# A change to a kernel

A Trainium2 kernel in raw Bass. Each change is traced through the code before it is run; then its result is given, and at the end why.

## The inputs

The reference program's inputs, by name, type and shape:

~~~text
x: float32 [64, 256, 256]
adj: float32 [256, 256]
L0_gnn_W1: float32 [256, 512]
L0_gnn_W2: float32 [512, 1024]
L0_gnn_W3: float32 [1024, 256]
L1_gnn_W1: float32 [256, 128]
L1_gnn_b1: float32 [128]
L1_gnn_W2: float32 [128, 256]
L1_gnn_b2: float32 [256]
~~~

## The kernel

This version passes the check below. Parts that the changes do not touch are left out, as marked.

~~~python
from contextlib import ExitStack
import concourse.bass as bass
from concourse import mybir
F32 = mybir.dt.float32
ALU = mybir.AluOpType
ACT = mybir.ActivationFunctionType
AX = mybir.AxisListType
P = 128
N = 256
NB = N // P
LAST = N - 2
C0 = 16
# ... lines 13 to 25 stand in the diff
SLOTS2 = 8
LEVELS = 4
NEAR = 1e-12
DEFLATE = 0.45 * 8 * 2.0 ** -24 / 2 ** 0.5
def gnn_spectral_kernel(nc, x, adj, g_w1, g_w2, g_w3, s_w1, s_b1, s_w2, s_b2, out):
# ... lines 31 to 40 left out
    with ExitStack() as ctx:
        def sb(name, shape):
            return ctx.enter_context(nc.sbuf_tensor(name, shape, F32))
# ... lines 44 to 50 left out
        cut = sb("cut", [P, KS])
        cut0 = sb("cut0", [P, C0])
        points0 = sb("points0", [P, C0])
        cnt0 = sb("cnt0", [P, C0])
        found0 = sb("found0", [P, NB, 4])
        index = sb("index", [P, NB])
# ... lines 57 to 60 left out
        v2 = sb("v2", [P, F])
        c1 = sb("c1", [P, 1])
        c2 = sb("c2", [P, F])
        mhalf = sb("mhalf", [P, NB])
# ... lines 65 to 71 stand in the diff
        A = sb("A", [P, NB, N])
        tmp = sb("tmp", [P, NB, N])
        QT = sb("QT", [P, NB, N])
        V = sb("V", [P, NB, N])
# ... lines 76 to 91 left out
        root_s = sb("root_s", [P, 2])
        sc = sb("sc", [P, 12])
        Eb = sb("Eb", [P, N])
        Db = sb("Db", [P, N])
# ... lines 96 to 105 stand in the diff
        lo = sb("lo", [P, NB])
        step = sb("step", [P, 1])
        lam = sb("lam", [P, NB])
        ext = sb("ext", [P, 8])
# ... lines 110 to 120 stand in the diff
        early = sb("early", [P, 2 * N])
# ... lines 122 to 132 stand in the diff
        lev = sb("lev", [P, 6, NB, 16])
        sgn = sb("sgn", [P, 4, NB])
        thr = sb("thr", [P, 2])
        T = sb("T", [P, NB, N])
# ... lines 137 to 181 left out
        diag_ready, diag_rows, tri_v, sturm_v, vec_v = sem("diag_ready"), sem("diag_rows"), sem("tri_v"), sem("sturm_v"), sem("vec_v")
# ... lines 183 to 188 left out
        w_ready, ln2_p, bias_rows = sem("w_ready"), sem("ln2_p"), sem("bias_rows")
        unit, evac, x1_ready, x1_saved = sem("unit"), sem("evac"), sem("x1_ready"), sem("x1_saved")
        ln2_v, h2_ready = sem("ln2_v"), sem("h2_ready")
        turned, turned_saved, projected, proj_saved = (
# ... lines 193 to 199 stand in the diff
        def blocks(k0):
# ... lines 201 to 215 stand in the diff
        NU = len(UNITS)
        AT = {n: i for i, n in enumerate(UNITS)}
        SIZE = {"agg": 4, "hid": 4, "agg2": 4, "hid2": 8, "g3": 16, "res": 4}
        PARTS = {"agg": 1, "hid": 1, "agg2": 1, "hid2": 2, "g3": 4, "res": 1}
# ... lines 220 to 234 stand in the diff
            return [i for i, m in slot if m == (2 if UNITS[i][0] == "hid" else SIZE[UNITS[i][0]]) - 1]
        @block.sync
        def _(sp):
            sp.dma_start(adj_sb[:, :, :], adj.rearrange("(b p) n -> p b n", p=P)).then_inc(load_adj, 16)
# ... lines 239 to 242 left out
            sp.dma_start(c2[:, :], s_b2.rearrange("(o n) -> o n", o=1).to_broadcast([P, F])).then_inc(load_w, 16)
            def load(dst, sems, pair):
                for j in range(2):
                    sp.dma_start(dst[:, j, :, :], xrows[bass.ds(2 * pair + j, 1), :, :, :]
                                 .rearrange("o p b f -> p (o b) f")).then_inc(sems[j], 16)
            def save_pair(pair):
                sp.wait_ge(x1_ready, 2 * pair + 3)
                for j in range(2):
                    sp.dma_start(x1rows[bass.ds(2 * pair + j, 1), :, :, :].rearrange("o p b f -> p (o b) f"),
# ... lines 252 to 257 left out
            with sp.Fori(0, PAIRS - 2) as t:
# ... lines 259 to 264 left out
            def load_one(b, slot):
                sp.dma_start(xin[:, slot, :, :], x1rows[bass.ds(b, 1), :, :, :]
                             .rearrange("o p b f -> p (o b) f")).then_inc(load_x1[slot], 16)
            def store_one(b, slot):
                sp.wait_ge(fin_ready, b + 2)
                sp.dma_start(outrows[bass.ds(b, 1), :, :, :].rearrange("o p b f -> p (o b) f"),
# ... lines 271 to 275 left out
            with sp.Fori(0, B // SLOTS2 - 1) as t:
# ... lines 277 to 282 left out
        def _(pool):
# ... lines 284 to 289 left out
            for i, value in enumerate((-1.0 / F, 1.0 / F, LN_EPS, -1.0)):
                pool.memset(coef[:, i, :], value).then_inc(consts, 1)
            for i, first in enumerate(FROM_ONE):
                pool.memset(primer[:, i:i + 1], 0.0).then_inc(first, 1)
            pool.wait_ge(consts, 10)
            pool.affine_select(out=ident[:, :, :], in_=ident[:, :, :], compare_op=ALU.not_equal, fill=1.0, base=0,
                               pattern=[[P, NB], [-1, N]], channel_multiplier=1).then_inc(consts, 1)
            pool.affine_select(out=below[:, :, :], in_=below[:, :, :], compare_op=ALU.is_gt, fill=0.0, base=0,
                               pattern=[[P, NB], [-1, N]], channel_multiplier=1).then_inc(consts, 1)
            pool.iota(cut[:, :], pattern=[[1, KS]], base=1, channel_multiplier=0,
                      allow_small_or_imprecise_dtypes=True).then_inc(consts, 1)
            pool.iota(cut0[:, :], pattern=[[1, C0]], base=1, channel_multiplier=C0,
                      allow_small_or_imprecise_dtypes=True).then_inc(consts, 1)
            pool.iota(index[:, :], pattern=[[P, NB]], base=0, channel_multiplier=1,
                      allow_small_or_imprecise_dtypes=True).then_inc(consts, 1)
            pool.wait_ge(consts, CONSTS)
            def keep_reflector(k, b0):
                pool.wait_ge(v_ready, k + 1)
                pool.tensor_copy(Eb[:, bass.ds(k, 1)], sc[:, 4:5])
                pool.tensor_copy(V[:, b0:NB, bass.ds(k, 1)].squeeze(2), v[:, b0:NB]).then_inc(v_saved, 1)
# ... lines 310 to 326 left out
                pool.wait_ge(load_xr[j], 16 * pair + 16)
                pool.wait_ge(evac, NU * pair + AT["res", j, 0] + 2)
                pool.tensor_tensor(xres[:, j, :, :], xres[:, j, :, :], res[:, j, :, :], ALU.add).then_inc(x1_ready, 1)
# ... lines 330 to 336 stand in the diff
                        if s in LN_AT:
                            ln_minus_mean(t + 1, LN_AT.index(s))
                        if s - 2 in LN_AT:
                            ln_scale(t + 1, LN_AT.index(s - 2))
# ... lines 341 to 346 left out
            for l in range(TREE):
# ... lines 348 to 350 left out
                pool.affine_select(out=first_halves, in_=whole, compare_op=ALU.is_ge, fill=0.0, base=-half,
# ... lines 352 to 354 left out
                pool.affine_select(out=first_halves, in_=first_halves, compare_op=ALU.is_ge, fill=0.0,
                                   base=2 * half - 1, pattern=[[2 * half, P // (2 * half)], [0, half]],
# ... lines 357 to 359 left out
            for l in range(TREE):
                pool.tensor_tensor(crossed[:, l, :, :], gramV[:, :, :],
                                   halves[:, l, :].unsqueeze(1).to_broadcast([P, 2, P]), ALU.mult).then_inc(crossed_s, 1)
            with pool.Fori(WITH_STEPS, PAIRS - 1) as t:
# ... lines 364 to 380 left out
            with pool.Fori(0, PAIRS) as t:
# ... lines 382 to 384 left out
        def _(act):
# ... lines 386 to 418 left out
                    act.wait_ge(x1_ready, 2 * pair + j + 1)
                act.activation(dst.rearrange("p a n -> p (a n)"), ring[i % 4][:, :],
                               ACT.Relu if stage in ("hid", "hid2") else ACT.Copy).then_inc(evac, 1)
# ... lines 422 to 429 stand in the diff
                        step_root(k, columns(k0))
                        for i in completed(work_beside[s - 1][1]) if s else []:
                            evacuate(t, i)
                        for j, at in enumerate(LN_AT):
                            if 0 <= s - at < 6 and (s - at) % 2 == 0:
                                LN[(s - at) // 2](t + 1, j)
                        for i in completed(work_beside[s][0]):
                            evacuate(t, i)
                    for i in completed(work_beside[-1][1]):
# ... lines 439 to 463 left out
            def pair_body(pair, more, joins=False):
                for f, (i, part, parts) in enumerate(FRAGS):
# ... lines 466 to 473 left out
            with act.Fori(WITH_STEPS, FIRST_ROUND) as t:
                pair_body(t, True)
            pair_body(FIRST_ROUND, True, True)
            with act.Fori(FIRST_ROUND + 1, PAIRS - 2) as t:
# ... lines 478 to 507 left out
            with act.Fori(0, B // SLOTS2 - 1) as t:
# ... lines 509 to 513 left out
        def _(dve):
            count = [0]
            def link(ins):
                count[0] += 1
                ins.then_inc(setup_v, 1)
                dve.wait_ge(setup_v, count[0])
# ... lines 520 to 528 left out
            link(dve.tensor_reduce(small[:, 0, :], A[:, :, :], AX.X, ALU.add))
            link(dve.tensor_tensor(tmp[:, :, :], adjT[:, :, :], adj_sb[:, :, :], ALU.add))
            link(dve.tensor_reduce(small[:, 1, :], tmp[:, :, :], AX.X, ALU.add))
            link(dve.tensor_tensor(small[:, 1, :], small[:, 1, :], small[:, 0, :], ALU.subtract))
            dve.tensor_scalar(small[:, 2, :], small[:, 1, :], 1e-30, None, ALU.max).then_inc(deg_ready, 1)
            dve.wait_ge(deg_root, 1)
            link(dve.reciprocal(small[:, 4, :], small[:, 3, :]))
# ... lines 536 to 552 left out
            def householder(k, k0, bl):
                b0, c0 = bl[0], columns(k0)
                def done(i):
                    dve.wait_ge(house_v, HOUSE * k + i + 1)
                def at(ins):
                    ins.then_inc(house_v, 1)
                half, inv_len, h_, beta, inv_h, head, scaled, uq, turn_w = (sc[:, i:i + 1] for i in range(1, 10))
                square, length = root_s[:, 0:1], root_s[:, 1:2]
                here = bass.ds(k + 1, 1)
                alpha = xr[:, here]
                done(0)
                dve.wait_ge(xrow, k + 1)
                at(dve.tensor_copy(xr[:, c0:N], p_x[:, c0:N]))
                done(1)
# ... lines 567 to 569 left out
                at(ins)
                at(dve.tensor_scalar(half, alpha, 0.0, 0.5, ALU.is_ge, ALU.subtract))
                dve.wait_ge(root, k + 1)
                at(dve.reciprocal(inv_len, length))
                done(3)
                at(dve.tensor_tensor(scaled, length, half, ALU.mult))
                at(dve.tensor_tensor(uq, square, half, ALU.mult))
                done(6)
                dve.wait_ge(v_saved, k + 1)
                at(dve.scalar_tensor_tensor(beta, inv_len, uq, scaled, ALU.mult, ALU.add))
                done(7)
                dve.scalar_tensor_tensor(qcol[:, b0:NB], A[:, b0:NB, here].squeeze(2), beta, pc[:, b0:NB],
                                         ALU.mult, ALU.add).then_inc(q_ready, 1)
                dve.scalar_tensor_tensor(v[:, b0:NB], ident[:, b0:NB, here].squeeze(2), beta, xc[:, b0:NB],
                                         ALU.mult, ALU.add).then_inc(v_ready, 1)
                at(dve.tensor_scalar(h_, alpha, beta, beta, ALU.add, ALU.mult))
                at(dve.tensor_scalar(head, alpha, beta, None, ALU.add))
                at(dve.tensor_scalar(alpha, alpha, beta, None, ALU.add))
                done(8)
                at(dve.reciprocal(inv_h, h_))
                done(11)
                dve.wait_ge(v_ready, k + 1)
                at(dve.tensor_scalar(vn[:, b0:NB], v[:, b0:NB], inv_h, -1.0, ALU.mult, ALU.mult))
                dve.wait_ge(q_ready, k + 1)
                at(dve.tensor_scalar(qn[:, b0:NB], qcol[:, b0:NB], inv_h, -1.0, ALU.mult, ALU.mult))
                dve.wait_ge(qrow, k + 1)
                at(dve.scalar_tensor_tensor(prods[:, NB - 1, c0:N], p_q[:, c0:N], 1.0, xr[:, c0:N],
                                            ALU.mult, ALU.mult, accum_out=uq))
                done(13)
                at(dve.scalar_tensor_tensor(col[:, b0:NB], vn[:, b0:NB], p_q[:, here],
                                            A[:, b0:NB, here].squeeze(2), ALU.mult, ALU.add))
                done(14)
                at(dve.tensor_scalar(turn_w, uq, inv_h, inv_h, ALU.mult, ALU.mult))
                done(16)
                at(dve.scalar_tensor_tensor(w[:, b0:NB], v[:, b0:NB], turn_w, qn[:, b0:NB], ALU.mult, ALU.add))
                done(17)
                at(dve.scalar_tensor_tensor(col[:, b0:NB], w[:, b0:NB], head, col[:, b0:NB], ALU.mult, ALU.add))
                done(18)
                dve.tensor_tensor(xc[:, b0:NB], col[:, b0:NB], below[:, b0:NB, here].squeeze(2),
# ... lines 609 to 612 left out
                at(ins)
                done(19)
                for b in bl:
                    ins = dve.scalar_tensor_tensor(A[:, b, c0:N], xr[:, c0:N], w[:, b:b + 1], A[:, b, c0:N],
                                                   ALU.mult, ALU.add)
# ... lines 618 to 624 stand in the diff
            for k in TAIL:
                householder(k, k, range(NB - 1, NB))
            dve.wait_ge(house_v, HOUSE * LAST + 1)
            dve.tensor_tensor(tmp[:, :, :], A[:, :, :], ident[:, :, :], ALU.mult).then_inc(diag_ready, 1)
            dve.wait_ge(diag_rows, 1)
            link(dve.tensor_copy(Db[:, :], p_q[:, 0:N]))
# ... lines 631 to 633 left out
            link(dve.tensor_tensor(ne2[:, :], Eb[:, :], Eb[:, :], ALU.mult))
            link(dve.tensor_scalar(ne2[:, :], ne2[:, :], 1e-30, -1.0, ALU.max, ALU.mult))
# ... lines 636 to 639 left out
            link(dve.tensor_tensor(tmp[:, 0, :], Db[:, :], pad[:, :], ALU.subtract))
            link(dve.tensor_tensor(tmp[:, 1, :], Db[:, :], pad[:, :], ALU.add))
            link(dve.tensor_reduce(ext[:, 0:1], tmp[:, 0, :], AX.X, ALU.min))
            link(dve.tensor_reduce(ext[:, 1:2], tmp[:, 1, :], AX.X, ALU.max))
            link(dve.tensor_tensor(ext[:, 2:3], ext[:, 1:2], ext[:, 0:1], ALU.subtract))
            link(dve.tensor_scalar(ext[:, 3:4], ext[:, 2:3], 5e-4, 1e-6, ALU.mult, ALU.add))
            link(dve.tensor_tensor(ext[:, 4:5], ext[:, 0:1], ext[:, 3:4], ALU.subtract))
# ... lines 647 to 693 stand in the diff
                link(dve.scalar_tensor_tensor(dgs[:, :], gramV[:, a, :], 1.0, ident[:, 0, 0:P], ALU.mult, ALU.mult,
                                              accum_out=dg[:, a:a + 1]))
            link(dve.tensor_scalar(dg[:, 0:2], dg[:, 0:2], 0.5, 1e-36, ALU.mult, ALU.max))
            link(dve.reciprocal(dg[:, 2:4], dg[:, 0:2]))
# ... lines 698 to 702 left out
            for q in range(4):
                for a in range(NB):
                    ins = dve.tensor_scalar(flat(tmp), ps[q][:, :], index[:, a:a + 1], None, ALU.is_le, ALU.add,
                                            accum_out=found0[:, a, q:q + 1])
                    link(ins)
# ... lines 708 to 735 stand in the diff
            dve.wait_ge(t_saved, JOINS)
            lam_all = lam[:, :].unsqueeze(1).to_broadcast([P, N, NB])
# ... lines 738 to 769 stand in the diff
            link(dve.tensor_reduce(gmin[:, :], gam[:, :, :].rearrange("p i a -> p a i"), AX.X, ALU.min))
            for b in range(NB):
                link(dve.tensor_scalar(hot[:, b, :], gam[:, :, b], gmin[:, b:b + 1], None, ALU.is_equal))
            link(dve.tensor_scalar(pad[:, :], Eb[:, :], -1.0, None, ALU.mult))
            link(dve.memset(mul_up[:, :, :], 0.0))
            link(dve.memset(mul_dn[:, :, :], 0.0))
            for b in range(NB):
                link(dve.tensor_tensor(mul_up[:, b, 0:N - 1], Rfb[:, 0:N - 1, b], pad[:, 0:N - 1], ALU.mult))
                link(dve.tensor_tensor(mul_dn[:, b, 1:N], Rfb[:, 0:N - 1, NB + b][:, ::-1], pad[:, 0:N - 1], ALU.mult))
            for b in range(NB):
                link(dve.tensor_tensor_scan(up[:, b, ::-1], mul_up[:, b, ::-1], hot[:, b, ::-1], 0.0, ALU.mult, ALU.add))
                link(dve.tensor_tensor_scan(dn[:, b, :], mul_dn[:, b, :], hot[:, b, :], 0.0, ALU.mult, ALU.add))
            link(dve.tensor_tensor(Z[:, :, :], up[:, :, :], dn[:, :, :], ALU.add))
            link(dve.tensor_tensor(Z[:, :, :], Z[:, :, :], hot[:, :, :], ALU.subtract))
            link(dve.tensor_tensor(Zsq[:, :, :], Z[:, :, :], Z[:, :, :], ALU.mult))
            dve.tensor_reduce(nrm[:, 0, :], Zsq[:, :, :], AX.X, ALU.add).then_inc(z_root_in, 1)
            dve.wait_ge(z_root, 1)
            link(dve.reciprocal(nrm[:, 2, :], nrm[:, 1, :]))
# ... lines 788 to 790 left out
            for b in range(NB):
                link(dve.tensor_tensor(T[:, b, :], ident[:, b, :], Db[:, :], ALU.mult))
# ... lines 793 to 798 left out
            for b in range(NB):
                link(dve.tensor_scalar(delta[:, b, :], lamrow[:, :], lam[:, b:b + 1], None, ALU.subtract))
            link(dve.tensor_tensor(tmp[:, :, :], delta[:, :, :], delta[:, :, :], ALU.mult))
            link(dve.tensor_scalar(tmp[:, :, :], tmp[:, :, :], NEAR, None, ALU.add))
            link(dve.reciprocal(winv[:, :, :], tmp[:, :, :]))
# ... lines 804 to 807 left out
            for n in range(REFINE):
                dve.wait_ge(gram, 2 * n + 1)
                link(dve.tensor_copy(flat(up), ps[2][:, :]))
                dve.tensor_tensor(flat(R), flat(ident), ps[1][:, :], ALU.subtract).then_inc(tz_ready, 1)
# ... lines 812 to 825 left out
            for level in range(LEVELS, -1, -1):
                nodes = 2 ** level
                size = N // nodes
                mass = lev[:, 0, :, 0:nodes]
                link(dve.tensor_reduce(mass, Zsq[:, :, :].rearrange("p a (m s) -> p a m s", s=size), AX.X, ALU.add))
                link(dve.tensor_reduce(sgn[:, 0, :], mass, AX.X, ALU.max))
                link(dve.tensor_tensor(mass, mass, sgn[:, 0, :].unsqueeze(2).to_broadcast([P, NB, nodes]),
                                       ALU.is_equal))
                t1, t2 = lev[:, 1, :, 0:nodes], lev[:, 2, :, 0:nodes]
                if level == LEVELS:
                    link(dve.tensor_tensor(t1, Z[:, :, 0:N:size], mass, ALU.mult))
                    link(dve.tensor_reduce(sgn[:, 1, :], t1, AX.X, ALU.add))
# ... lines 838 to 840 left out
                m = size // 2
                link(dve.tensor_tensor(t1, Z[:, :, m - 1:N:size], Eabs[:, m - 1:N:size].unsqueeze(1)
                                       .to_broadcast([P, NB, nodes]), ALU.mult))
                link(dve.tensor_tensor(t2, Z[:, :, m:N:size], Eb[:, m - 1:N:size].unsqueeze(1)
                                       .to_broadcast([P, NB, nodes]), ALU.mult))
                link(dve.tensor_tensor(t1, t1, t2, ALU.add))
                link(dve.tensor_tensor(t1, t1, mass, ALU.mult))
                link(dve.tensor_reduce(sgn[:, 1, :], t1, AX.X, ALU.add))
                link(dve.tensor_scalar(sgn[:, 2, :], sgn[:, 1, :], 0.0, 2.0, ALU.is_lt, ALU.mult))
# ... lines 850 to 852 left out
                link(dve.tensor_tensor(sgn[:, 2, :], sgn[:, 2, :], sgn[:, 3, :], ALU.subtract))
# ... lines 854 to 867 left out
            link(dve.tensor_reduce(usum[:, :], U[:, :, :], AX.X, ALU.add))
            for b in range(NB):
                link(dve.tensor_scalar(shift[:, b, :], c2[:, :], usum[:, b:b + 1], None, ALU.mult))
            def statistics(j, slot, turn):
                dve.wait_ge(load_x1[slot], 16 * turn + 16)
# ... lines 873 to 881 left out
            def save_spec(pair, j):
                dve.wait_ge(spectral, 2 * pair + j + 1)
                dve.tensor_tensor(spec[:, j, :, :],
                                  p2[j][1][:, NB * HS:2 * NB * HS].rearrange("p (a d) -> p a d", a=NB),
                                  floor.unsqueeze(1).to_broadcast([P, NB, HS]), ALU.max).then_inc(spec_saved, 1)
# ... lines 887 to 893 left out
            def body(pair, q, more, turn):
# ... lines 895 to 898 left out
                if more:
                    after = (q + 2) % (SLOTS2 // 2)
                    dve.wait_ge(ln2_v, 4 * NB * (pair + 2))
                    for j in range(2):
                        statistics(j, 2 * after + j, turn + (q + 2) // (SLOTS2 // 2))
# ... lines 904 to 923 left out
            with dve.Fori(0, B // SLOTS2 - 1) as t:
# ... lines 925 to 929 left out
        def _(pe):
# ... lines 931 to 937 left out
            def row(dst, col, bl):
                for b in bl:
                    ins = pe.transpose(dst[:, P * b:P * b + P], col(b).to_broadcast([P, P]), ident[:, 0, 0:P])
# ... lines 941 to 943 left out
            def group(dst, terms):
                return [(dst, a, b, n == 0, n == len(terms) - 1) for n, (a, b) in enumerate(terms)]
            def unit_matmuls(i):
# ... lines 947 to 949 left out
                if stage == "agg":
                    return sum([group(half[f], [(h[:, j, b, P * f:P * f + P], weightT[:, b, :]) for b in range(NB)])
# ... lines 952 to 954 left out
                if stage == "agg2":
                    return sum([group(half[c], [(hid[:, j, b, P * (2 * q + c):P * (2 * q + c) + P], weightT[:, b, :])
                                                for b in range(NB)]) for c in range(2)], [])
                if stage == "hid2":
                    return sum([group(half[c], [(w2[:, d, P * (2 * q + c):P * (2 * q + c) + P], agg2T[:, j, d, :])
                                                for d in range(H1B)]) for c in range(2)], [])
                if stage == "g3":
                    return sum([group(half[m], [(hid2T[:, j, d, P * m:P * m + P], w3[:, d, :]) for d in range(H2B)])
                                for m in range(NB)], [])
                return sum([group(half[m], [(weightT[:, b, P * m:P * m + P], g3[:, j, b, :]) for b in range(NB)])
                            for m in range(NB)], [])
            BEFORE = {"hid": "agg", "agg2": "hid", "hid2": "agg2", "g3": "hid2", "res": "g3"}
            def unit_waits(pair, i):
                stage, j, _ = UNITS[i]
# ... lines 969 to 971 left out
                else:
                    need = max(n for n, (st, jj, _) in enumerate(UNITS) if st == BEFORE[stage] and jj == j)
                    pe.wait_ge(evac, NU * pair + max(need, i - 4) + 2)
            def work(pair, i, first, last):
                if first == 0:
                    unit_waits(pair, i)
                mms = unit_matmuls(i)
                for dst, a, b, start, stop in mms[first:last]:
                    ins = pe.matmul(dst, a, b, start=start, stop=stop)
                if last == len(mms):
# ... lines 982 to 988 left out
                row(p_x, lambda b: xc[:, b:b + 1], bl).then_inc(xrow, 1)
            def step_q(k, bl):
                pe.wait_ge(q_ready, k + 1)
# ... lines 992 to 1000 stand in the diff
                        step_x(k, bl)
                        for i, m in work_beside[s][0]:
                            work(t, i, m, m + 1)
                        step_q(k, bl)
                        for i, m in work_beside[s][1]:
# ... lines 1006 to 1012 left out
            pe.matmul(p_x[:, 5:6], A[:, NB - 1, N - 2:N - 1].to_broadcast([P, P]), ident[:, NB - 1, N - 1:N],
# ... lines 1014 to 1019 left out
            for n, (b, a) in enumerate(((0, 0), (1, 0), (1, 1))):
                ins = pe.transpose(ps[2][:, P * n:P * n + P], V[:, b, P * a:P * a + P], ident[:, 0, 0:P])
            ins.then_inc(gram_v, 1)
            with pe.Fori(WITH_STEPS, FIRST_ROUND) as t:
# ... lines 1024 to 1026 left out
            for c in range(C0):
                ins = pe.transpose(ps[c // 4][:, P * (c % 4):P * (c % 4) + P], cnt0[:, c:c + 1].to_broadcast([P, P]),
# ... lines 1029 to 1051 left out
            def first_rows(_):
                pe.wait_ge(t_saved, 2 * TREE)
                pe.matmul(ps[0][:, 0:N], Tt[:, 0, 0, :], VT[:, 0:2, :].rearrange("p a n -> p (a n)"), start=True, stop=True).then_inc(t_made, 1)
            def first_applied(_):
# ... lines 1056 to 1060 left out
            def second_rows(_):
                pe.wait_ge(t_saved, 2 * TREE + 2)
                pe.matmul(ps[0][:, 0:N], V[:, 1, P:2 * P], QT[:, 1, :], start=True, stop=True).then_inc(t_made, 1)
            def second_solved(_):
                pe.wait_ge(t_saved, 2 * TREE + 3)
                pe.matmul(ps[0][:, N:2 * N], Tt[:, 0, 1, :], M2[:, :], start=True, stop=True).then_inc(t_made, 1)
            def second_applied(_):
# ... lines 1068 to 1072 left out
            for f in range(len(FRAGS)):
# ... lines 1074 to 1076 left out
                fragment(FIRST_ROUND, f)
            with pe.Fori(FIRST_ROUND + 1, PAIRS - 2) as t:
# ... lines 1079 to 1100 left out
            def ztz(n):
                pe.wait_ge(tz_ready, n + 1)
                product(ps[0], Zt, up).then_inc(gram, 1)
# ... lines 1104 to 1107 left out
            def eigenvectors(_):
# ... lines 1109 to 1111 left out
                pe.matmul(ps[3][:, N:2 * N], c1[:, 0:1].to_broadcast([P, P]), v2[:, :], start=True, stop=True)
                pe.transpose(ps[3][:, 0:P], c1[:, 0:1].to_broadcast([P, P]), ident[:, 0, 0:P]).then_inc(bias_rows, 1)
# ... lines 1114 to 1116 left out
            BETWEEN = dict(zip(range(REFINE_AT, 2 * len(FRAGS), REFINE_EVERY), between))
# ... lines 1118 to 1136 left out
            def second(pair, s, more):
                for j in range(2):
                    pe.wait_ge(turned_saved, 2 * pair + j + 1)
                    run(sum([group(p2[j][1][:, HS * r:HS * r + HS],
                                   [(h2T[:, j, f, P * r:P * r + P], v1[:, f, :]) for f in range(FB)])
                             for r in range(NB)], [])).then_inc(projected, 1)
                for j in range(2):
                    pe.wait_ge(proj_saved, 2 * pair + j + 1)
                    run(sum([group(p2[j][1][:, HS * (NB + m):HS * (NB + m) + HS],
# ... lines 1146 to 1153 left out
                for j in range(2):
                    pe.wait_ge(back_saved, 2 * pair + j + 1)
                    pe.wait_ge(fin_ready, 2 * pair + 1)
                    run(sum([group(p2[j][3][:, F * m:F * m + F], [(backT[:, j, P * m:P * m + P], v2[:, :])])
# ... lines 1158 to 1160 left out
            with pe.Fori(0, PAIRS // 2 - 1) as t:
# ... lines 1162 to 1167 left out
def kernel(**inputs):
# ... lines 1169 to 1174 left out
    for name in _INS:
        a = _np.ascontiguousarray(inputs[name])
        arrays[f"in_{name}_dram"] = a
        args.append(nc.dram_tensor(f"in_{name}_dram", a.shape, _mybir.dt.from_np(a.dtype), kind="ExternalInput").ap())
    for i, (shape, dtype) in enumerate(_OUTS):
        dt = _mybir.dt.from_np(_np.dtype(dtype))
        args.append(nc.dram_tensor(f"out_{i}_dram", shape, dt, kind="ExternalOutput").ap())
# ... lines 1182 to 1184 left out
~~~

## The check

Each version is built for the chip and then run in the instruction-level simulator with its race detector on. The run must end, and the outputs must be finite and agree with the reference within bounds. A version can fail by a data race, a semaphore race, a deadlock, NaN or inf, wrong values, a read of memory that it has not written, or a refusal by the build. The simulator fills memory that was never written with NaN and refuses most reads of bytes that still belong to an earlier tile.

## Change 1, to the kernel above

~~~diff
--- before.py
+++ after.py
@@ -13,13 +13,10 @@
 KS = 20
 ROUNDS = 2
 REFINE = 2
-UNROLL = 15
+ROUNDS_OF = 16
+TWO_WAY = P // ROUNDS_OF
 LN_EPS = 1e-5
 HOUSE = 20
-TURN = 4 * UNROLL + 4
-STURM0 = TURN * ((N - 1) // UNROLL) + 5
-STURM = STURM0 + 4
-VTURN = 3 * UNROLL + 4
 CONSTS = 15
 TREE = 7
 JOINS = 2 * TREE + 5
@@ -65,7 +62,6 @@
         coef = sb("coef", [P, 4, NB])
         tiny = sb("tiny", [P, 1])
         pad = sb("pad", [P, N])
-        guard = sb("guard", [P, 2 * NB])
         adj_sb = sb("adj_sb", [P, NB, N])
         adjT = sb("adjT", [P, NB, N])
         weightT = sb("weightT", [P, NB, N])
@@ -96,10 +92,9 @@
         ne2 = sb("ne2", [P, N])
         Eabs = sb("Eabs", [P, N])
         points = sb("points", [P, NB, KS])
-        piv = sb("piv", [P, UNROLL + 1, NB * KS])
-        negs = sb("negs", [P, UNROLL, NB * KS])
-        nec = sb("nec", [P, UNROLL])
-        pinv = sb("pinv", [P, NB * KS])
+        negs = sb("negs", [P, ROUNDS_OF * 2 * NB * KS])
+        pinv = sb("pinv", [P, 2, NB * KS])
+        meet = sb("meet", [P, 3, NB * KS])
         cnt = sb("cnt", [P, NB * KS])
         below_j = sb("below_j", [P, NB, KS])
         found = sb("found", [P, NB])
@@ -110,11 +105,8 @@
         before_y = sb("before_y", [P, 2 * N])
         Y = before_y[:, :].rearrange("p (n b) -> p n b", b=NB)
         Gn, Rn = before_y[:, 0:N].rearrange("p (a n) -> p a n", a=2), before_y[:, N:2 * N]
-        qc = sb("qc", [P, UNROLL + 1, 2 * NB])
-        rc = sb("rc", [P, UNROLL, 2 * NB])
-        nefc = sb("nefc", [P, UNROLL, 2 * NB])
         shared = sb("shared", [P, 12 * N])
-        NEfb, Qfb, Rfb = (shared[:, 4 * N * i:4 * N * i + 4 * N].rearrange("p (n c) -> p n c", c=2 * NB) for i in range(3))
+        Qfb, Rfb = (shared[:, 4 * N * i:4 * N * i + 4 * N].rearrange("p (n c) -> p n c", c=2 * NB) for i in range(2))
         crossed = shared[:, 0:TREE * N].rearrange("p (l a n) -> p l a n", l=TREE, a=2)
         VT = shared[:, TREE * N + TREE * P:12 * N].rearrange("p (a n) -> p a n", a=3)
         halves = shared[:, TREE * N:TREE * N + TREE * P].rearrange("p (l n) -> p l n", l=TREE)
@@ -122,11 +114,9 @@
         gam = early[:, :].rearrange("p (n b) -> p n b", b=NB)
         M2, Xn = early[:, 0:N], early[:, N:2 * N]
         gmin = sb("gmin", [P, NB])
-        hot = sb("hot", [P, NB, N])
-        mul_up = sb("mul_up", [P, NB, N])
-        mul_dn = sb("mul_dn", [P, NB, N])
-        up = sb("up", [P, NB, N])
-        dn = sb("dn", [P, NB, N])
+        ahead = sb("ahead", [P, 5 * NB * N])
+        hot, mul_up, mul_dn, up, dn = (ahead[:, NB * N * i:NB * N * (i + 1)].rearrange("p (b n) -> p b n", b=NB)
+                                       for i in range(5))
         Z = sb("Z", [P, NB, N])
         Zsq = sb("Zsq", [P, NB, N])
         nrm = sb("nrm", [P, 6, NB])
@@ -193,7 +183,7 @@
             sem("turned"), sem("turned_saved"), sem("projected"), sem("proj_saved"))
         spectral, spec_saved, back, back_saved = sem("spectral"), sem("spec_saved"), sem("back"), sem("back_saved")
         s_out, fin_ready, shifted, stored = sem("s_out"), sem("fin_ready"), sem("shifted"), sem("stored")
-        LN_AT = (2, 8)
+        LN_AT = (1, 5)
         FROM_ONE = (v_saved, house_v, sturm_v, vec_v, evac, x1_ready, fin_ready)
         primer = sb("primer", [P, len(FROM_ONE)])
         block = ctx.enter_context(nc.Block())
@@ -201,15 +191,14 @@
             return range(1 if k0 + 1 >= P else 0, NB)
         def columns(k0):
             return max(k0, P) if k0 + 1 >= P else k0
-        WIDE, LONG, NARROW = (7, 4), (7, 3), (5, 3)
-        GROUPS = [(0, 2, 14, WIDE), (2, 4, 14, WIDE), (4, 6, 14, WIDE), (6, 8, 14, WIDE), (8, 9, 15, LONG),
-                  (9, 11, 18, NARROW), (11, 13, 18, NARROW), (13, 16, 18, NARROW)]
+        GROUPS = [(0, 3, 10, 0.64), (3, 7, 11, 0.64), (7, 10, 12, 0.64), (10, 11, 12, 0.64), (11, 12, 13, 0.64),
+                  (12, 19, 13, 0.62), (19, 21, 14, 0.62)]
         WITH_STEPS = GROUPS[-1][1]
         FIRST_STEP = [sum((b - a) * n for a, b, n, _ in GROUPS[:g]) for g in range(len(GROUPS))]
         TAIL = range(FIRST_STEP[-1] + (GROUPS[-1][1] - GROUPS[-1][0]) * GROUPS[-1][2], LAST)
         PAIRS = B // 2
         REFINE_AT, REFINE_EVERY, TURN_AT, VECTORS_AT = 14, 4, 56, 60
-        FIRST_ROUND = WITH_STEPS + 4
+        FIRST_ROUND = WITH_STEPS + 2
         UNITS = [(s, j, q) for s, parts in
                  (("agg", 1), ("hid", NB), ("agg2", H1B // 2), ("hid2", H2B // 2), ("g3", 1), ("res", 1))
                  for j in range(2) for q in range(parts)]
@@ -220,15 +209,13 @@
         FRAGS = [(i, p, PARTS[st]) for i, (st, _, _) in enumerate(UNITS) for p in range(PARTS[st])]
         WORK = [(i, m, SIZE[st] // (2 if st == "hid" else SIZE[st])) for i, (st, _, _) in enumerate(UNITS)
                 for m in range(2 if st == "hid" else SIZE[st])]
-        def beside(steps, slots):
-            filled = [[[] for _ in slots] for _ in range(steps)]
-            at_slot, room = 0, slots[0]
+        def beside(steps, share):
+            filled = [([], []) for _ in range(steps)]
+            total, done = sum(size for _, _, size in WORK), 0
             for i, m, size in WORK:
-                while room <= 0:
-                    at_slot += 1
-                    room += slots[at_slot % len(slots)]
-                filled[at_slot // len(slots)][at_slot % len(slots)].append((i, m))
-                room -= size
+                step, place = divmod(done * steps / total, 1)
+                filled[int(step)][int(place >= share)].append((i, m))
+                done += size
             return filled
         REFLECTORS_AT = 10
         def completed(slot):
@@ -330,7 +317,7 @@
             for j in range(2):
                 ln_minus_mean(0, j)
                 ln_scale(0, j)
-            for (first, last, steps, slots), k0 in zip(GROUPS, FIRST_STEP):
+            for (first, last, steps, share), k0 in zip(GROUPS, FIRST_STEP):
                 with pool.Fori(first, last) as t:
                     for s in range(steps):
                         keep_reflector(steps * t + (k0 - steps * first) + s, blocks(k0)[0])
@@ -422,8 +409,8 @@
             for j in range(2):
                 for part in LN:
                     part(0, j)
-            for (first, last, steps, slots), k0 in zip(GROUPS, FIRST_STEP):
-                work_beside = beside(steps, slots)
+            for (first, last, steps, share), k0 in zip(GROUPS, FIRST_STEP):
+                work_beside = beside(steps, share)
                 with act.Fori(first, last) as t:
                     for s in range(steps):
                         k = steps * t + (k0 - steps * first) + s
@@ -618,7 +605,7 @@
                 at(ins)
             dve.wait_ge(house_v, 1)
             dve.tensor_tensor(xc[:, :], A[:, :, 0], below[:, :, 0], ALU.mult).then_inc(col_ready, 1)
-            for (first, last, steps, slots), k0 in zip(GROUPS, FIRST_STEP):
+            for (first, last, steps, share), k0 in zip(GROUPS, FIRST_STEP):
                 with dve.Fori(first, last) as t:
                     for s in range(steps):
                         householder(steps * t + (k0 - steps * first) + s, k0, blocks(k0))
@@ -647,47 +634,63 @@
             for b in range(NB):
                 link(dve.tensor_copy(lo[:, b:b + 1], ext[:, 4:5]))
             link(dve.scalar_tensor_tensor(step[:, :], ext[:, 3:4], 2.0, ext[:, 2:3], ALU.mult, ALU.add))
-            def sturm_counts(base, pts, chains, width):
-                W = chains * width
+            sturm = [1]
+            def sturm_counts(pts, W):
+                size = ROUNDS_OF * 2 * W
+                piv = [ahead[:, size * i:size * i + size].rearrange("p (c d w) -> p c d w", c=ROUNDS_OF, d=2)
+                       for i in range(2)]
+                signs = negs[:, 0:size].rearrange("p (c d w) -> p c d w", c=ROUNDS_OF, d=2)
                 def at(ins):
                     ins.then_inc(sturm_v, 1)
-                dve.wait_ge(sturm_v, base)
-                at(dve.tensor_scalar(piv[:, UNROLL, 0:W], pts, Db[:, 0:1], -1.0, ALU.subtract, ALU.mult))
-                at(dve.memset(negs[:, :, 0:W], 0.0))
-                dve.wait_ge(sturm_v, base + 2)
-                at(dve.tensor_scalar(negs[:, 0, 0:W], piv[:, UNROLL, 0:W], 0.0, None, ALU.is_lt))
-                with dve.Fori(0, (N - 1) // UNROLL) as g:
-                    turn = base + 3 + TURN * g
-                    dve.wait_ge(sturm_v, turn)
-                    at(dve.tensor_scalar(nec[:, :], ne2[:, bass.ds(g * UNROLL, UNROLL)], 1.0, None, ALU.mult))
-                    at(dve.tensor_copy(piv[:, 0, 0:W], piv[:, UNROLL, 0:W]))
-                    dve.wait_ge(sturm_v, turn + 2)
-                    at(dve.tensor_tensor(piv[:, 1:UNROLL + 1, 0:W],
-                                         Db[:, bass.ds(g * UNROLL + 1, UNROLL)].unsqueeze(2)
-                                         .to_broadcast([P, UNROLL, W]),
-                                         pts.unsqueeze(1).to_broadcast([P, UNROLL, W]), ALU.subtract))
-                    for c in range(UNROLL):
-                        for a in range(chains):
-                            lane = slice(a * width, a * width + width)
-                            dve.wait_ge(sturm_v, turn + 3 + (4 * c - chains + a + 1 if c else 0))
-                            ins = dve.reciprocal(pinv[:, lane], piv[:, c, lane])
-                            ins.then_inc(sturm_v, 2 // chains)
-                        for a in range(chains):
-                            lane = slice(a * width, a * width + width)
-                            dve.wait_ge(sturm_v, turn + 3 + 4 * c + (a + 1) * 2 // chains)
-                            ins = dve.scalar_tensor_tensor(piv[:, c + 1, lane], pinv[:, lane], nec[:, c:c + 1],
-                                                           piv[:, c + 1, lane], ALU.mult, ALU.add)
-                            ins.then_inc(sturm_v, 2 // chains)
-                    dve.wait_ge(sturm_v, turn + TURN - 1)
-                    at(dve.scalar_tensor_tensor(negs[:, :, 0:W], piv[:, 1:UNROLL + 1, 0:W], 0.0, negs[:, :, 0:W],
-                                                ALU.is_lt, ALU.add))
-                dve.wait_ge(sturm_v, base + STURM0 - 2)
-                at(dve.tensor_reduce(cnt[:, 0:W], negs[:, :, 0:W].rearrange("p i c -> p c i"), AX.X, ALU.add))
+                    sturm[0] += 1
+                    return sturm[0]
+                def minus_points(g):
+                    i, n = ROUNDS_OF * g, ROUNDS_OF if g < TWO_WAY else 1
+                    for d, diag in ((0, Db[:, i:i + n]), (1, Db[:, N - n - i:N - i][:, ::-1])):
+                        ins = dve.tensor_tensor(piv[g % 2][:, 0:n, d, :],
+                                                diag.unsqueeze(2).to_broadcast([P, n, W]),
+                                                pts.unsqueeze(1).to_broadcast([P, n, W]), ALU.subtract)
+                        made = at(ins)
+                    return made
+                dve.wait_ge(sturm_v, sturm[0])
+                at(dve.memset(signs, 0.0))
+                ready = minus_points(0)
+                pivot_made, counted = [ready, ready], ready
+                for g in range(TWO_WAY):
+                    for c in range(ROUNDS_OF):
+                        if c == 2:
+                            dve.wait_ge(sturm_v, counted)
+                            minus_points(g + 1)
+                        i = ROUNDS_OF * g + c
+                        here = piv[g % 2][:, c, :, :]
+                        there = piv[g % 2][:, c + 1, :, :] if c + 1 < ROUNDS_OF else piv[(g + 1) % 2][:, 0, :, :]
+                        inverse_made = [0, 0]
+                        for d in range(2):
+                            dve.wait_ge(sturm_v, pivot_made[d])
+                            inverse_made[d] = at(dve.reciprocal(pinv[:, d, 0:W], here[:, d, :]))
+                        for d, off in ((0, i), (1, N - 2 - i)):
+                            dve.wait_ge(sturm_v, inverse_made[d])
+                            pivot_made[d] = at(dve.scalar_tensor_tensor(
+                                there[:, d, :], pinv[:, d, 0:W], ne2[:, off:off + 1], there[:, d, :],
+                                ALU.mult, ALU.add))
+                    counted = at(dve.scalar_tensor_tensor(signs, piv[g % 2], 0.0, signs, ALU.is_lt, ALU.add))
+                down, up_ = piv[TWO_WAY % 2][:, 0, 0, :], piv[(TWO_WAY - 1) % 2][:, ROUNDS_OF - 1, 1, :]
+                dve.wait_ge(sturm_v, sturm[0])
+                at(dve.tensor_tensor(meet[:, 0, 0:W], down, up_, ALU.add))
+                dve.wait_ge(sturm_v, sturm[0])
+                at(dve.tensor_scalar(meet[:, 1, 0:W], pts, Db[:, P:P + 1], -1.0, ALU.subtract, ALU.mult))
+                at(dve.tensor_reduce(cnt[:, 0:W], signs.rearrange("p c d w -> p w (c d)"), AX.X, ALU.add))
+                dve.wait_ge(sturm_v, sturm[0])
+                at(dve.scalar_tensor_tensor(meet[:, 2, 0:W], up_, 0.0, cnt[:, 0:W], ALU.is_lt, ALU.subtract))
+                at(dve.tensor_tensor(meet[:, 1, 0:W], meet[:, 0, 0:W], meet[:, 1, 0:W], ALU.is_lt))
+                dve.wait_ge(sturm_v, sturm[0])
+                at(dve.tensor_tensor(cnt[:, 0:W], meet[:, 1, 0:W], meet[:, 2, 0:W], ALU.subtract))
+                dve.wait_ge(sturm_v, sturm[0])
             link(dve.tensor_scalar(step[:, :], step[:, :], 1.0 / (P * C0 + 1), None, ALU.mult))
             dve.scalar_tensor_tensor(points0[:, :], cut0[:, :], step[:, 0:1], ext[:, 4:5].to_broadcast([P, C0]),
                                      ALU.mult, ALU.add).then_inc(sturm_v, 1)
-            sturm_counts(2, points0[:, :], 1, C0)
-            dve.wait_ge(sturm_v, STURM0 + 1)
+            sturm[0] += 1
+            sturm_counts(points0[:, :], C0)
             dve.tensor_copy(cnt0[:, :], cnt[:, 0:C0]).then_inc(cnt_ready, 1)
             dve.wait_ge(gram_saved, 1)
             for a in range(2):
@@ -708,28 +711,16 @@
             dve.tensor_reduce(found[:, :], found0[:, :, :], AX.X, ALU.add).then_inc(found_ready, 1)
             dve.wait_ge(found_ready, 1)
             link(dve.scalar_tensor_tensor(lo[:, :], found[:, :], step[:, 0:1], lo[:, :], ALU.mult, ALU.add))
-            with dve.Fori(0, ROUNDS) as r:
-                base = r * STURM + STURM0 + 1
-                def done(i):
-                    dve.wait_ge(sturm_v, base + i)
-                def at(ins):
-                    ins.then_inc(sturm_v, 1)
-                done(0)
-                dve.tensor_scalar(step[:, :], step[:, :], 1.0 / (KS + 1), None, ALU.mult).then_inc(sturm_v, 1)
-                done(1)
-                at(dve.scalar_tensor_tensor(points[:, :, :], cut[:, :].unsqueeze(1).to_broadcast([P, NB, KS]),
-                                            step[:, 0:1], lo[:, :].unsqueeze(2).to_broadcast([P, NB, KS]),
-                                            ALU.mult, ALU.add))
-                sturm_counts(base + 2, points[:, :, :].rearrange("p a c -> p (a c)"), NB, KS)
-                M = STURM0 + 1
-                done(M)
-                at(dve.tensor_tensor(below_j[:, :, :], cnt[:, 0:NB * KS].rearrange("p (a c) -> p a c", a=NB),
-                                     index[:, :].unsqueeze(2).to_broadcast([P, NB, KS]), ALU.is_le))
-                done(M + 1)
-                at(dve.tensor_reduce(found[:, :], below_j[:, :, :], AX.X, ALU.add))
-                done(M + 2)
-                at(dve.scalar_tensor_tensor(lo[:, :], found[:, :], step[:, 0:1], lo[:, :], ALU.mult, ALU.add))
-            dve.wait_ge(sturm_v, STURM * ROUNDS + STURM0 + 1)
+            for r in range(ROUNDS):
+                link(dve.tensor_scalar(step[:, :], step[:, :], 1.0 / (KS + 1), None, ALU.mult))
+                link(dve.scalar_tensor_tensor(points[:, :, :], cut[:, :].unsqueeze(1).to_broadcast([P, NB, KS]),
+                                              step[:, 0:1], lo[:, :].unsqueeze(2).to_broadcast([P, NB, KS]),
+                                              ALU.mult, ALU.add))
+                sturm_counts(points[:, :, :].rearrange("p a c -> p (a c)"), NB * KS)
+                link(dve.tensor_tensor(below_j[:, :, :], cnt[:, :].rearrange("p (a c) -> p a c", a=NB),
+                                       index[:, :].unsqueeze(2).to_broadcast([P, NB, KS]), ALU.is_le))
+                link(dve.tensor_reduce(found[:, :], below_j[:, :, :], AX.X, ALU.add))
+                link(dve.scalar_tensor_tensor(lo[:, :], found[:, :], step[:, 0:1], lo[:, :], ALU.mult, ALU.add))
             dve.scalar_tensor_tensor(lam[:, :], step[:, 0:1].to_broadcast([P, NB]), 0.5, lo[:, :],
                                      ALU.mult, ALU.add).then_inc(lam_ready, 1)
             dve.wait_ge(lam_ready, 1)
@@ -738,32 +729,26 @@
             link(dve.tensor_tensor(Y[:, :, :], Db[:, :].unsqueeze(2).to_broadcast([P, N, NB]), lam_all, ALU.subtract))
             link(dve.tensor_copy(Qfb[:, :, 0:NB], Y[:, :, :]))
             link(dve.tensor_copy(Qfb[:, :, NB:2 * NB], Y[:, ::-1, :]))
-            link(dve.tensor_copy(NEfb[:, 0:N - 1, 0:NB], ne2[:, 0:N - 1].unsqueeze(2).to_broadcast([P, N - 1, NB])))
-            link(dve.tensor_copy(NEfb[:, 0:N - 1, NB:2 * NB],
-                                 ne2[:, 0:N - 1][:, ::-1].unsqueeze(2).to_broadcast([P, N - 1, NB])))
-            with dve.Fori(0, (N - 1) // UNROLL) as g:
-                turn = VTURN * g + 1
-                dve.wait_ge(vec_v, turn)
-                dve.tensor_scalar(qc[:, :, :], Qfb[:, bass.ds(g * UNROLL, UNROLL + 1), :], 1.0, None,
-                                  ALU.mult).then_inc(vec_v, 1)
-                dve.tensor_scalar(nefc[:, :, :], NEfb[:, bass.ds(g * UNROLL, UNROLL), :], 1.0, None,
-                                  ALU.mult).then_inc(vec_v, 1)
-                for c in range(UNROLL):
-                    def done(j):
-                        dve.wait_ge(vec_v, turn + 2 + 3 * c + j)
-                    done(0)
-                    dve.reciprocal(rc[:, c, :], qc[:, c, :]).then_inc(vec_v, 1)
-                    done(1)
-                    dve.scalar_tensor_tensor(guard[:, :], rc[:, c, :], 1e20, nefc[:, c, :],
-                                             ALU.min, ALU.mult).then_inc(vec_v, 1)
-                    done(2)
-                    dve.tensor_tensor(qc[:, c + 1, :], qc[:, c + 1, :], guard[:, :], ALU.add).then_inc(vec_v, 1)
-                dve.wait_ge(vec_v, turn + VTURN - 2)
-                dve.tensor_scalar(Qfb[:, bass.ds(g * UNROLL + 1, UNROLL), :], qc[:, 1:UNROLL + 1, :], 1.0, None,
-                                  ALU.mult).then_inc(vec_v, 1)
-                dve.tensor_scalar(Rfb[:, bass.ds(g * UNROLL, UNROLL), :], rc[:, :, :], 1e20, None,
-                                  ALU.min).then_inc(vec_v, 1)
-            dve.wait_ge(vec_v, VTURN * ((N - 1) // UNROLL) + 1)
+            chains = [slice(0, NB), slice(NB, 2 * NB)]
+            for i in range(N - 1):
+                for d, lane in enumerate(chains):
+                    if i:
+                        dve.wait_ge(vec_v, 4 * i + d)
+                    dve.reciprocal(Rfb[:, i, lane], Qfb[:, i, lane]).then_inc(vec_v, 1)
+                for d, (lane, off) in enumerate(zip(chains, (i, N - 2 - i))):
+                    dve.wait_ge(vec_v, 4 * i + 2 + d)
+                    dve.scalar_tensor_tensor(Qfb[:, i + 1, lane], Rfb[:, i, lane], ne2[:, off:off + 1],
+                                             Qfb[:, i + 1, lane], ALU.mult, ALU.add).then_inc(vec_v, 1)
+            dve.wait_ge(vec_v, 4 * (N - 1) + 1)
+            RF, QF = Rfb[:, 0:N - 1, :], Qfb[:, 1:N, :]
+            link(dve.tensor_scalar(RF, RF, 1e20, None, ALU.min))
+            for lane, offs, diag in ((chains[0], ne2[:, 0:N - 1], Y[:, :, :]),
+                                     (chains[1], ne2[:, 0:N - 1][:, ::-1], Y[:, ::-1, :])):
+                link(dve.tensor_tensor(QF[:, :, lane], RF[:, :, lane],
+                                       offs.unsqueeze(2).to_broadcast([P, N - 1, NB]), ALU.mult))
+                link(dve.tensor_tensor(QF[:, :, lane], QF[:, :, lane], diag[:, 1:N, :], ALU.add))
+            link(dve.reciprocal(RF, Qfb[:, 0:N - 1, :]))
+            link(dve.tensor_scalar(RF, RF, 1e20, None, ALU.min))
             link(dve.tensor_tensor(gam[:, :, :], Qfb[:, :, 0:NB], Y[:, :, :], ALU.subtract))
             link(dve.tensor_tensor(gam[:, :, :], gam[:, :, :], Qfb[:, ::-1, NB:2 * NB], ALU.add))
             link(dve.tensor_tensor(gam[:, :, :], gam[:, :, :], gam[:, :, :], ALU.mult))
@@ -992,9 +977,9 @@
                 row(p_q, lambda b: qcol[:, b:b + 1], bl).then_inc(qrow, 1)
             pe.wait_ge(load_w, 16 * 7)
             pe.wait_ge(w_ready, 1)
-            for (first, last, steps, slots), k0 in zip(GROUPS, FIRST_STEP):
+            for (first, last, steps, share), k0 in zip(GROUPS, FIRST_STEP):
                 bl = blocks(k0)
-                work_beside = beside(steps, slots)
+                work_beside = beside(steps, share)
                 with pe.Fori(first, last) as t:
                     for s in range(steps):
                         k = steps * t + (k0 - steps * first) + s
~~~

### Trace

1. The hunks in order.
   - Constants: `UNROLL`, `TURN`, `STURM*` and `VTURN` go; `ROUNDS_OF = 16` and `TWO_WAY = 8` arrive.
   - Buffers: `guard`, `nec`, `qc`, `rc`, `nefc` and the `piv` tensor go. `negs` and `pinv` change shape and `meet` is new. `NEfb` goes, and `Qfb`, `Rfb` move inside `shared`. `hot`, `mul_up`, `mul_dn`, `up`, `dn` become views of `ahead`.
   - Schedule: `LN_AT` is (1, 5), there are new `GROUPS`, `FIRST_ROUND = WITH_STEPS + 2`, and `beside` takes a share.
   - Pool, ACT, DVE and PE loops take the new tuple.
   - The Sturm count runs from both ends, statically unrolled, on `sturm_v`. The refinement rounds become a Python loop.
   - The pivot recurrence for vectors runs in place on `Qfb`/`Rfb` with `vec_v`, followed by a clamping pass.

2. Space. Floats per partition removed: 4 + 640 + 600 + 15 + 40 + 64 + 60 + 60 = 1483. Added: 1280 + 80 + 120 = 1480. `ahead` is 5·2·256 = 2560, the sum of the five old tensors. No growth.

3. Do the groups cover every reflector? 30 + 44 + 36 + 12 + 13 + 91 + 28 = 254 = `LAST`. `FIRST_STEP` is 0, 30, 74, 110, 122, 135, 226. First k of each group: t=3 gives 33−3 = 30; t=7 gives 84−10 = 74; t=12 gives 156−21 = 135; t=19 gives 266−40 = 226. The last is k = 253, with `here` = 254, in bounds. `TAIL` is now `range(254, 254)`, empty, so `for k in TAIL` does nothing, and `HOUSE * LAST + 1` = 5081 still matches 254 steps.

4. Steps 127 to 134 now run with both blocks. Does block 0 stay right? `v` in block 0 is `ident`·beta + `xc`, and `xc` is masked by `below`, so both terms are zero there. `V` receives zeros. This is the treatment of any finished row inside a block. At k0 = 135, `columns` gives 135 and `blocks` gives block 1. Closed.

5. Can `beside` produce a deadlock? Inside a trip, ACT evacuates slot 1 of step s only after `step_root` of s+1, which needs PE's `step_x` after slot 1. A unit starting in slot 1 must therefore not need one completed in that same slot. Sizes 4, 8, 16 suggest H1B = 4, H2B = 8, so 22 units and total 144. Starts: 0, 4, 8, 12, 16, 20, 24, 28, 32, 36, 40, 48, …, 96, 104, 120, 136, 140.
   - Unit 2 starts at 8 and needs unit 0, last piece 3. Unit 21 starts at 140 and needs unit 19, last piece 135. Other gaps are at least 9.
   - Slot 1 is widest at 10 steps: 0.36·14.4 = 5.18, so only the gaps of 5 matter.
   - Piece 3 is below the first split for every group (9.2, 8.4, 7.7, 7.1, 6.9, 6.4): slot 0. Piece 135 is below the last split (138.8, 139.3, 139.7, 140.0 or 139.8, 140.1): slot 0.
   No such pair shares a slot 1. Slot 0 is evacuated in its own step without needing `step_q`. Largest `done` is below 144, so the step index stays in range.

6. `LN_AT = (1, 5)`. ACT runs the parts of j=0 at s = 1, 3, 5 and of j=1 at 5, 7, 9. At s=5 the enumeration puts j=0's third part before j=1's first, so the old order survives. Pool runs 1, 3, 5, 7 in the same order. The shortest group has s up to 9, so every part runs. The pieces of `agg` are positions 0 to 7, at the latest in slot 1 of step 0, and ACT evacuates that slot before the LN parts of s=1. The waits inside the LN helpers are left out.

7. `FIRST_ROUND` is 23 and `WITH_STEPS` 21. The later loop runs 24 to `PAIRS - 2`; B is in left-out lines. All printed users take the names.

8. Sturm semaphore, first call. The primer gives 1 and `points0` gives 2, matching `sturm[0]`. `memset` 3, `minus_points(0)` 4 and 5, so `pivot_made` = [5, 5]. c=0: reciprocals 6, 7; updates wait 6, 7 and give 8, 9. c=1 waits 8, 9. All increments after the primer are from DVE, which the Trainium skill's queue page calls strict FIFO, and each data dependency also has its own wait.

9. Are the two `piv` buffers reused safely? At c=2 of group g, `minus_points(g + 1)` overwrites group g−1's buffer after waiting for `counted`, the last reader. The update at c=15 reads row 0 of that buffer; its wait on `inverse_made` is numerically above the two fills. The counting instruction of g reads rows 0 to 15; row 15 was written at c=14 and waited for by c=15's reciprocals. `signs` is waited for through `counted`. At g=7, `minus_points(8)` has n=1: `Db[128]` forward and `Db[127]` backward, legal. Buffers need 2·1280 = 2560 floats, exactly `ahead`. Printed users of `hot`, `up` and the rest come later in DVE order.

10. Is the count right? Forward pivots 0 to 127 cover rows 0 to 127. Backward pivots 0 to 127 cover rows 255 to 128. `down` is the forward pivot of row 128, `piv[0]` row 0; `up_` is `piv[1]` row 15, backward of row 128. Inertia is the total minus (`up_` < 0) plus (`down + up_ − (d128 − x)` < 0). `meet[1]` is d128 − x, then the comparison; `meet[2]` is (`up_` < 0) − cnt; their difference is exactly this. The off-diagonals end at `ne2[127]` for both directions, the links 127–128 and 128–127+1: forward i=127 links 127 to 128. Backward at i=127 gives 256−2−127 = 127 and produces position 128 of that chain (row 127), which is unused. Good. The reduce merges (c d), strides 2W and W, legally. Each `meet` read follows a wait on `sturm[0]`.

11. Rounds: `points` is linked before use, `cnt` is waited for before `below_j`, and W = 40 writes all of `cnt`.

12. `vec_v`: primer 1. i=0 reciprocals make 2, 3; updates wait 2, 3 and make 4, 5; i=1 waits 4, 5. i=254 ends at 1021 = 4·255 + 1. The first wait on 1 is gone. Could the wait for 2 be met by the second reciprocal with the primer still missing? DVE has long since waited for `v_saved` increments that Pool issues after the `vec_v` primer, and the GpSimd queue is described as FIFO. Completion of hundreds of later Pool steps, with waits on `consts` in between, leaves the primer far behind; a strict detector that ignores Pool's order remains a slight doubt.

13. Region moves: `Qfb` is 0:4N and `Rfb` 4N:8N of `shared`, over `crossed` and part of `halves`. `dve.wait_ge(t_saved, JOINS)` precedes the first write; the old views covered all 12N behind the same wait.

14. Does the missing clamp give NaN? Q = 0 gives R = inf, the next Q is −inf as `ne2` is nonzero by its 1e-30 floor, then R = −0 and the product is 0. No inf·0 occurs. `min` 1e20 then clamps, Q is rebuilt from clamped R and `Y`, forward and reversed with matching `ne2`, and R again from Q. Row N−1 of `Rfb` is never read. In the meeting sum, inf in both terms would need an exact zero pivot on each side of row 128; improbable.

15. No fault follows from the printed lines. The riskiest new access is the overwrite of `piv` in `ahead`, closed by `dve.wait_ge(sturm_v, counted)`. Remaining doubts are the empty `TAIL` and LN helpers in left-out lines, and the removed first `vec_v` wait. The forecast is a pass.

Verdict before the run: it passes the check (chance of passing: 79 in 100).

### Result

The version passed the check. It also gave the right result on a Trainium2 chip.

## Why change 1 passed

A near version failed with a data race:

~~~text
RaceCondition: Single-core race (core 0)
READ(ahead) without proper synchronization with prior op WRITE(ahead) which is DVE instruction #6831, but this READ is only synchronized with DVE instructions through #6830.
Prior Instruction I-11688 : DVE TensorScalarPtr wait:S[sturm_v]>=537 out=[dt.float32@ahead_set:[[2560, 128], [1, 16]]] in=[dt.float32@pinv_set:[[80, 128], [1, 16]], dt.float32@ne2_set+127:[[256, 128], [1, 1]], dt.float32@ahead_set:[[2560, 128], [1, 16]]] op0=AluOpType.mult reverse0=False op1=AluOpType.add reverse1=False apply_transpose=False is_tensor_scalar_addr=False is_scalar_tensor_tensor=True is_tensor_tensor_scan=False negate_second_output=False  update:S[sturm_v]++1
[cut]
~~~

From that version to this one:

~~~diff
--- before.py
+++ after.py
@@ -676,4 +676,5 @@
                     counted = at(dve.scalar_tensor_tensor(signs, piv[g % 2], 0.0, signs, ALU.is_lt, ALU.add))
                 down, up_ = piv[TWO_WAY % 2][:, 0, 0, :], piv[(TWO_WAY - 1) % 2][:, ROUNDS_OF - 1, 1, :]
+                dve.wait_ge(sturm_v, sturm[0])
                 at(dve.tensor_tensor(meet[:, 0, 0:W], down, up_, ALU.add))
                 dve.wait_ge(sturm_v, sturm[0])
@@ -733,5 +734,5 @@
                 for d, lane in enumerate(chains):
                     if i:
-                        dve.wait_ge(vec_v, 4 * i - 1 + d)
+                        dve.wait_ge(vec_v, 4 * i + d)
                     dve.reciprocal(Rfb[:, i, lane], Qfb[:, i, lane]).then_inc(vec_v, 1)
                 for d, (lane, off) in enumerate(zip(chains, (i, N - 2 - i))):
~~~

The easiest place to break was the end of `sturm_counts`. The last updates of g = 7, c = 15 write row 0 of `piv[0]`, and `down` reads that row as the first input of the `meet[:, 0, 0:W]` add. Of the two `piv` buffers the signs pass in between reads only `piv[1]`, so nothing before the add waits for those updates. The line that holds it is `dve.wait_ge(sturm_v, sturm[0])` in front of the add.

The near version lacks it. Its message names the writer: output and third input in `ahead` at offset 0, 16 wide (`C0`), scalar `ne2_set+127`, the forward update at i = 127, DVE #6831. Counting `sturm_v`: each of 128 steps adds 4, each group adds 2 fills and 1 count; the last forward reciprocal makes 537, the forward update 539, the backward 540. The reader is synchronized only through #6830, which fits the last wait being on reciprocals. The cut message does not print the reader, but the code leaves only the add: it is the one instruction that reads `ahead` at offset 0 between that update and the next wait on `sturm[0]`.

The rule is from the message and a skill page: DVE queue order does not make a same-engine read-after-write safe; a semaphore wait does.

The near version also waited `4 * i - 1 + d` on `vec_v`. With the primer, chain d's update of step i−1 makes 4i + d, so that wait was one short.

The trace in hindsight. The forecast was right. Step 10 has only the sentence "Each `meet` read follows a wait on `sturm[0]`", which does not cover the first add, since that reads `down` and `up_` and not `meet`; the wait before it, the critical one, was never singled out, and step 15 names the `counted` wait as riskiest instead. Step 12 recounted `vec_v` correctly.

Step 10 is false in "`ne2[127]` for both directions, the links 127–128 and 128–127+1": both use the one link 127–128. Its "produces position 128 of that chain (row 127), which is unused" is right.

Step 8's "each data dependency also has its own wait" is too wide: each is covered, but the counting instruction has no wait of its own and rests on those of c=15's reciprocals.

Step 5 guessed H1B and H2B; steps 6 and 7 rested on left-out lines. The pass shows that neither these nor step 12's primer doubt hid a fault that the simulator reports, though it does not confirm the guessed values; the chip gave the right result too.

To carry over. When a DVE recurrence is unrolled into alternating buffers, check that a wait for the last update's own increment or for that of a later DVE compute instruction, or an explicit drain, stands between the last update and the first read of its final value, since an instruction between them may read only the other buffer.
